# A change to a kernel

A Trainium2 kernel in Tile. Each change is traced through the code before it is run; then its result is given, and at the end why.

## The inputs

From the reference program:

~~~python
kernel_name = 'mk_xattn_seq_d4_seqx_r4_3fb1d8'
~~~

The reference program's inputs, by name, type and shape:

~~~text
x: float32 [16, 100, 512]
ctx_2048: float32 [16, 361, 512]
mask_Bx1xSxS2_ff0: float32 [16, 1, 100, 361]
mask_BxS2_bf1: bool [16, 361]
L0_xattn_Wq: float32 [512, 512]
L0_xattn_bq: float32 [512]
L0_xattn_Wk: float32 [512, 128]
L0_xattn_bk: float32 [128]
L0_xattn_Wv: float32 [512, 128]
L0_xattn_bv: float32 [128]
L0_xattn_Wo: float32 [512, 512]
L0_xattn_bo: float32 [512]
L0_xattn_gamma: float32 [512]
L0_xattn_beta: float32 [512]
L1_xattn_ln1_w: float32 [512]
L1_xattn_ln1_b: float32 [512]
L1_xattn_ln2_w: float32 [512]
L1_xattn_ln2_b: float32 [512]
L1_xattn_maa_x: float32 [512]
L1_xattn_maa_w1: float32 [512, 160]
L1_xattn_maa_w2: float32 [5, 32, 512]
L1_xattn_maa_stack: float32 [1, 5, 512]
L1_xattn_time_decay: float32 [512]
L1_xattn_td_w1: float32 [512, 64]
L1_xattn_td_w2: float32 [64, 512]
L1_xattn_u: float32 [32, 16, 1]
L1_xattn_Wr: float32 [512, 512]
L1_xattn_Wk: float32 [512, 512]
L1_xattn_Wv: float32 [512, 512]
L1_xattn_Wg: float32 [512, 512]
L1_xattn_Wo: float32 [512, 512]
L1_xattn_gn_w: float32 [512]
L1_xattn_gn_b: float32 [512]
L1_xattn_ffn_maa_k: float32 [512]
L1_xattn_ffn_maa_r: float32 [512]
L1_xattn_Wfk: float32 [512, 512]
L1_xattn_Wfr: float32 [512, 512]
L1_xattn_Wfv: float32 [512, 512]
L2_xattn_ln1_w: float32 [512]
L2_xattn_ln1_b: float32 [512]
L2_xattn_q_w: float32 [512, 512]
L2_xattn_q_b: float32 [512]
L2_xattn_k_w: float32 [512, 512]
L2_xattn_k_b: float32 [512]
L2_xattn_v_w: float32 [512, 512]
L2_xattn_v_b: float32 [512]
L2_xattn_cproj_w: float32 [512, 512]
L2_xattn_cproj_b: float32 [512]
L2_xattn_ln2_w: float32 [512]
L2_xattn_ln2_b: float32 [512]
L2_xattn_fc_w: float32 [512, 2048]
L2_xattn_fc_b: float32 [2048]
L2_xattn_proj_w: float32 [2048, 512]
L2_xattn_proj_b: float32 [512]
L3_xattn_ln1_w: float32 [512]
L3_xattn_ln1_b: float32 [512]
L3_xattn_ln2_w: float32 [512]
L3_xattn_ln2_b: float32 [512]
L3_xattn_maa_x: float32 [512]
L3_xattn_maa_w1: float32 [512, 160]
L3_xattn_maa_w2: float32 [5, 32, 512]
L3_xattn_maa_stack: float32 [1, 5, 512]
L3_xattn_time_decay: float32 [512]
L3_xattn_td_w1: float32 [512, 64]
L3_xattn_td_w2: float32 [64, 512]
L3_xattn_u: float32 [32, 16, 1]
L3_xattn_Wr: float32 [512, 512]
L3_xattn_Wk: float32 [512, 512]
L3_xattn_Wv: float32 [512, 512]
L3_xattn_Wg: float32 [512, 512]
L3_xattn_Wo: float32 [512, 512]
L3_xattn_gn_w: float32 [512]
L3_xattn_gn_b: float32 [512]
L3_xattn_ffn_maa_k: float32 [512]
L3_xattn_ffn_maa_r: float32 [512]
L3_xattn_Wfk: float32 [512, 512]
L3_xattn_Wfr: float32 [512, 512]
L3_xattn_Wfv: float32 [512, 512]
~~~

## The kernel

This version passes the check below. Parts that the changes do not touch are left out, as marked.

~~~python
from contextlib import ExitStack
from itertools import cycle
import concourse.bass as bass
import concourse.tile as tile
from concourse import mybir
from concourse.masks import make_identity
from concourse._compat import with_exitstack
F32 = mybir.dt.float32
U8 = mybir.dt.uint8
AF = mybir.ActivationFunctionType
ALU = mybir.AluOpType
AX = mybir.AxisListType
B, L, E, S2 = 16, 100, 512, 361
NC = E // 128
G = 4
NG = B // G
T = G * L
# ... lines 18 to 27 left out
def xattn_sequence(ctx: ExitStack, tc: tile.TileContext, d: dict, out: bass.AP):
    nc = tc.nc
    PSUM = bass.MemoryType.PSUM
    const = ctx.enter_context(tc.tile_pool(name="const", bufs=1))
    xpool = ctx.enter_context(tc.tile_pool(name="xres", bufs=1))
    wring = ctx.enter_context(tc.tile_pool(name="wring", bufs=5))
    def psum_bank(es, name, bufs):
        pool = es.enter_context(tc.tile_pool(name=name, bufs=bufs, space=PSUM))
        return lambda n: pool.tile([128, 512], F32, tag="mm", name=n)
# ... lines 37 to 56 left out
    def mm(**kw):
        pin(nc.tensor.matmul(**kw))
    def turn(out, in_, ident):
        pin(nc.tensor.transpose(out, in_, ident))
    def project_pinned(ps, lhs, rhs, n=NC):
        for c in range(n):
            mm(out=ps, lhsT=lhs(c), rhs=rhs(c), start=(c == 0), stop=(c == n - 1))
    class Filler:
        def __init__(self):
            self.pieces, self.later, self.open, self.closed, self.slot = [], [], None, None, 0
        def add(self, us, slot, fn, then=None, delay=1, chain=None):
# ... lines 68 to 107 left out
        def carry(self, slots):
            self.pieces = [(us, s - slots, *rest) for us, s, *rest in self.pieces]
            self.later = [(s - slots, fn) for s, fn in self.later]
            self.closed = None if self.closed is None else self.closed - slots
# ... lines 112 to 115 left out
    class Slots:
        def __init__(self, banks):
            self.now, self.due, self.turns, self.readers = 0, {}, cycle(banks), {}
        def defer(self, k, fn):
            todo = [fn]
            once = lambda: todo and todo.pop()()
            self.due.setdefault(self.now + k, []).append(once)
            return once
        def begin(self):
            for fn in self.due.pop(self.now, []):
                fn()
        def bank(self):
            t = next(self.turns)
            self.readers.pop(id(t), lambda: None)()
            return t
        def read_later(self, bank, fn):
            once = self.readers[id(bank)] = self.defer(1, fn)
            return once
    ident = const.tile([128, 128], F32, name="ident")
    make_identity(nc, ident)
# ... lines 136 to 138 left out
    nc.vector.tensor_reduce(heads8, ident.rearrange("p (h j) -> p h j", j=16), AX.X, ALU.add)
    xb = [xpool.tile([L, E], F32, tag=f"x{b}", name=f"x{b}") for b in range(B)]
    def ln_stats(pool, rows, eps, name, vector=nc.vector, gpsimd=nc.gpsimd):
        n = len(rows)
# ... lines 143 to 145 left out
        for i, row in enumerate(rows):
            st = pool.tile([L, 6], F32, tag="st", name=f"st_{name}_{i}")
            vector.bn_stats(out=st, in_=row)
            vector.bn_aggr(out=mv[:, i, :], in_=st)
        gpsimd.tensor_scalar(ve, mv[:, :, 1], eps, None, ALU.add)
        gpsimd.tensor_tensor(rstd, ve, mhalf[:L, :n], ALU.pow)
        return mv, rstd
    def ln_to_channels(pool, g, w, bb, dst, eps, name, bank):
        rows = [xb[g * G + i] for i in range(G)]
        mv, rstd = ln_stats(pool, rows, eps, name)
        xn = []
        for i in range(G):
            t = pool.tile([L, E], F32, tag="xn", bufs=G + 1, name=f"xn_{name}_{i}")
            nc.vector.tensor_scalar(
                t, rows[i], mv[:, i, 0:1], rstd[:, i : i + 1], ALU.subtract, ALU.mult
            )
            xn.append(t)
        for c in range(NC):
            ps = bank(f"lnT_{name}_{c}")
            for i in range(G):
                nc.tensor.transpose(
                    ps[:, i * L : (i + 1) * L], xn[i][:, c * 128 : (c + 1) * 128], ident[:L, :L]
# ... lines 168 to 172 left out
    def layer0(next_weights):
        with ExitStack() as es:
            one = es.enter_context(tc.tile_pool(name="l0_one", bufs=1))
# ... lines 176 to 184 left out
            rows = one.tile([L, 3, E], F32, name="l0_rows")
# ... lines 186 to 188 left out
            i32 = ident.rearrange("p (r s) -> p s r", s=32)
# ... lines 190 to 193 left out
            nms = [one.tile([L, 4, 128], F32, name=f"nm{i}") for i in range(2)]
# ... lines 195 to 211 left out
            def chain(fill, us, slot, ps, lhs, rhs, then, n=NC, delay=1):
                bank_of = []
                key = object()
                def step(c):
                    if c == 0:
                        bank_of.append(ps())
                    mm(out=bank_of[0][1], lhsT=lhs(c), rhs=rhs(c), start=(c == 0), stop=(c == n - 1))
# ... lines 219 to 253 left out
            def values(fill, b, slot=0):
                vb = []
                key = object()
                def step(j):
                    if j == 0:
                        vb.append(bank(f"v_{b}"))
                    k0 = KEYS[j][0]
                    project_pinned(
                        vb[0][:KW, j * 128 : (j + 1) * 128],
                        lambda c: live[b]["ct"][:, c, k0 : k0 + KW], lambda c: wv[:, c, :],
                    )
                def then():
                    v = vb[0][:KW, : 3 * 128].rearrange("p (j r h s) -> p h j r s", j=3, h=2, s=16)
# ... lines 267 to 271 left out
            def turn_mask(fill, b, slot=0):
                mt = []
                def step():
                    mt.append(bank(f"mT_{b}"))
                    for j, (k0, _) in enumerate(KEYS):
                        turn(mt[0][:KW, j * L : (j + 1) * L], live[b]["mask"][:, k0 : k0 + KW], ident[:L, :L])
# ... lines 278 to 282 left out
            def maxima(b, x):
                par, q = x // 4, x % 4
                mask, kz = live[b]["mask"], live[b]["kz"]
                nm, qz = nms[b % 2], qzs[b // G]
                sl = slice(b % G * L, (b % G + 1) * L)
                ss = [score() for r in range(4)]
                for r in BURST:
                    rs = slice(32 * r, 32 * r + 32)
                    mm(
                        out=ss[r][:L, :S2], lhsT=qz[rs, q, sl], rhs=kz[rs, par, :],
                        start=True, stop=True,
                    )
                for r in range(4):
                    junk = two.tile([L, S2], F32, tag="junk", bufs=1, name=f"junk_{b}_{par}_{q}_{r}")
                    col = 32 * r + par
                    vector.tensor_tensor_reduce(
                        out=junk, in0=ss[r][:L, :S2], in1=mask, scale=-1.0, scalar=FLT_MAX,
                        op0=ALU.add, op1=ALU.min, accum_out=nm[:, q, col : col + 1],
                    )
            def turn_maxima(b):
                ps = bank(f"nmT_{b}")
                for q in BURST:
                    turn(ps[:, q * L : (q + 1) * L], nms[b % 2][:, q, :], ident[:L, :L])
# ... lines 306 to 308 left out
            def weights(fill, b, k):
# ... lines 310 to 312 left out
                sl = slice(b % G * L, (b % G + 1) * L)
                pt = t["pt"][k] = two.tile([KW, 4, T], F32, tag="pt", bufs=7, name=f"pt0_{b}_{k}")
                st = [score() for r in range(4)]
                for r in BURST:
                    rs = slice(32 * r, 32 * r + 32)
                    mm(
                        out=st[r][:KW, :T], lhsT=t["kz"][rs, par, k0 : k0 + KW],
                        rhs=qzs[b // G][rs, :, sl], start=True, stop=False,
                    )
                for r in range(4):
                    rs = slice(32 * r, 32 * r + 32)
                    mm(
                        out=st[r][:KW, :T], lhsT=msel[rs, par, :], rhs=t["nx"][rs, :],
                        start=False, stop=True,
                    )
                for r in range(4):
                    vector.tensor_tensor(
                        pt[:, r, :].rearrange("p (q t) -> p q t", t=L),
                        st[r][:KW, :T].rearrange("p (q t) -> p q t", t=L),
                        t["maskT"][:, j, None, :].to_broadcast([KW, 4, L]), ALU.add,
# ... lines 333 to 343 left out
            def attend(fill, b, k, slot):
                par, j = k // 3, k % 3
                n = KEYS[j][1]
                def step():
                    if k == 0:
                        live[b]["acc"] = ps_acc.tile([128, 512], F32, tag="acc", name=f"acc_{b}")
                    for r in range(4):
                        rs = slice(32 * r, 32 * r + 32)
                        mm(
                            out=live[b]["acc"][rs, :T], lhsT=vzs[b % 2][:n, j, par, rs],
# ... lines 354 to 356 left out
            def sums(fill, b, par, slot):
                def step(q):
                    for r in range(4):
                        rs = slice(32 * r, 32 * r + 32)
                        mm(
                            out=live[b]["acc"][rs, T : T + L], lhsT=osel[:, 4 * par + q, :],
# ... lines 363 to 375 left out
            def divide(fill, b, slot):
                rb = []
                def step():
                    rb.append(bank(f"rb_{b}"))
                    for q in range(4):
                        mm(
# ... lines 382 to 384 left out
                def then():
                    y = live[b]["y"]
                    vector.tensor_tensor(y, rb[0][:, :T], y, ALU.mult)
                fill.add(1.0, slot, step, then, 1, object())
            def output(fill, b, slot):
# ... lines 390 to 398 left out
                def scaled():
                    v, mv, rstd = st["v"], st["mv"], st["rstd"]
                    vector.tensor_scalar(
                        v, v, mv[:, 0, 0:1], rstd[:, 0:1], ALU.subtract, ALU.mult
                    )
                    gpsimd.tensor_tensor(v, v, rows[:, 1, :], ALU.mult)
                    gpsimd.tensor_tensor(xb[b], v, rows[:, 2, :], ALU.add)
# ... lines 406 to 418 left out
            nc.sync.dma_start(out=rows, in_=d["L0_rows"].partition_broadcast(L))
            h8 = heads8.rearrange("p (r two) -> p two r", two=2)
            vector.tensor_reduce(par01, h8, AX.X, ALU.add)
            vector.tensor_scalar(bqs, bq, 0.25, None, ALU.mult)
            vector.tensor_scalar(kb, par01, bk, None, ALU.mult)
            m2 = one.tile([128, 2], F32, name="l0_m2")
            vector.tensor_reduce(m2, i32[:, 0:2, :], AX.X, ALU.add)
            vector.tensor_copy(msel, m2[:, :, None].to_broadcast([128, 2, KW]))
            for t in nms + vzs + [osel]:
                gpsimd.memset(t, 0.0)
            for i in range(8):
                gpsimd.memset(osel[:, i, i : i + 1], 1.0)
                vector.tensor_copy(
                    rsel[:, i % 4, :].rearrange("p (r h c) -> p h r c", h=2, c=16)[:, i // 4],
                    i32[:, i, :, None].to_broadcast([128, 4, 16]),
# ... lines 434 to 451 left out
            project_pinned(ps[:L, :], lambda q: bv.to_broadcast([128, L]), lambda q: wo[:, q, :])
            vector.tensor_tensor(rows[:, 0, :], ps[:L, :], rows[:, 0, :], ALU.add)
            ORDER = ["S0", "S1", "T0", "S2", "T1", "S3", "T2", "S4", "T3", "S5", "T4", "S6", "T5", "S7"]
            for b in range(B):
# ... lines 456 to 461 left out
                gpsimd.tensor_tensor(xb[b], xb[b], rows[:, 0, :], ALU.add)
# ... lines 463 to 480 left out
                if bi < 3 and g + 1 < NG:
                    for q in ((0, 1), (2,), (3,))[bi]:
                        queries(fill, g + 1, q, 4)
                share = fill.total() / len(ORDER)
                due = 0.0
                for slot, (kind, i) in enumerate(ORDER):
                    fill.slot = slot
                    if kind == "T":
                        weights(fill, b, int(i))
                    elif more:
                        maxima(b + 1, int(i))
                    if slot == 0:
                        fill.close()
                        turn_maxima(b)
                    due = fill.run(slot, due + share)
                fill.carry(len(ORDER))
                if b == 1:
                    next_weights()
            attend(fill, B - 1, 5, 0)
            sums(fill, B - 1, 0, 0)
            sums(fill, B - 1, 1, 0)
            divide(fill, B - 1, 1)
            output(fill, B - 1, 2)
            for slot in range(8):
                fill.run(slot, 100.0)
            fill.drain()
    def rwkv_vecs(pool, n):
        t = pool.tile([128, len(RWKV_VECS), NC], F32, tag="vec", name=f"vec_{n}")
        nc.sync.dma_start(out=t, in_=d[f"L{n}_vec"])
        return {k: t[:, i, :] for i, k in enumerate(RWKV_VECS)}
    def rwkv(n, ws, next_weights, last):
        with ExitStack() as es:
            one = es.enter_context(tc.tile_pool(name=f"l{n}a_one", bufs=1))
            two = es.enter_context(tc.tile_pool(name=f"l{n}a_two", bufs=2))
            dram = es.enter_context(
# ... lines 516 to 524 stand in the diff
            w2a = one.tile([128, E], F32, name="maa_w2a")
            nc.sync.dma_start(out=w2a, in_=d[f"L{n}_maa_w2"][0:128, :])
            w2b = one.tile([96, E], F32, name="td_maa_w2")
            nc.sync.dma_start(out=w2b[:64], in_=d[f"L{n}_td_w2"])
            nc.sync.dma_start(out=w2b[64:], in_=d[f"L{n}_maa_w2"][128:160, :])
            td1 = one.tile([128, NC, 64], F32, name="td_w1")
            nc.sync.dma_start(out=td1, in_=d[f"L{n}_td_w1"].rearrange("(c p) n -> p c n", p=128))
            st01 = one.tile([128, NC, B, 2], F32, name="st01")
            nc.sync.dma_start(out=st01, in_=d["st01"])
            s0 = two.tile([128, NC, B, 16], F32, tag="xm", bufs=3, name="s0")
            nc.sync.dma_start(out=s0, in_=d["s0"])
            for k in ("Wk", "Wv", "Wr", "Wg", "Wo"):
                if k not in ws:
                    ws[k] = load_w(d[f"L{n}_{k}"], f"l{n}_{k}")
            gwb = one.tile([128, 2, NC], F32, name="gwb")
            nc.vector.tensor_scalar(gwb[:, 0, :], vec["gn_w"], 0.5, None, ALU.mult)
            nc.vector.tensor_scalar(gwb[:, 1, :], vec["gn_b"], 0.5, None, ALU.mult)
            eps = one.tile([128, 1], F32, name="eps")
            nc.gpsimd.memset(eps, 1e-5)
            ones = one.tile([128, 128], F32, name="ones")
            nc.vector.tensor_copy(
                ones.rearrange("p (h i) -> p h i", i=16),
                heads8[:, :, None].to_broadcast([128, 8, 16]),
            )
            mean = one.tile([128, 128], F32, name="mean")
# ... lines 550 to 563 stand in the diff
            gat = one.tile([128, 4, 32], F32, name="gat")
            nc.gpsimd.memset(gat, 0.0)
            for jg in range(4):
                nc.vector.tensor_copy(
                    gat[:, jg, :].rearrange("p (h g q) -> p g q h", g=4, q=4)[:, jg],
                    heads8.rearrange("p (q h) -> p q h", h=2),
                )
                nc.vector.tensor_tensor(
                    gat[:, jg, :].rearrange("p (h j) -> p h j", j=16),
                    gat[:, jg, :].rearrange("p (h j) -> p h j", j=16),
                    share[:, :, None].to_broadcast([128, 2, 16]), ALU.add,
                )
            s0r = one.tile([128, 4, NC, 4, B], F32, name="s0r")
            for r in range(4):
                rs = slice(32 * r, 32 * r + 32)
                ps = slots.bank()
                for c in range(NC):
                    for jq in range(4):
                        mm(
                            out=ps[32 * jq : 32 * jq + 32, c * 64 : (c + 1) * 64], lhsT=ident[rs, rs],
                            rhs=s0[rs, c].rearrange("p b (g q) -> p q g b", q=4)[:, jq],
                            start=True, stop=True,
                        )
                scalar.copy(s0r[:, r].rearrange("p c g b -> p (c g b)"), ps[:, : NC * 64])
            steps = lambda t: t.rearrange("p (b t) -> p b t", t=L)
            stage = lambda name: two.tile([128, 512], F32, tag="stage", bufs=6, name=name)
            put = {}
            pieces = []
            begun = []
            added = {g: [] for g in range(NG)}
            cm = {}
            nws = {}
            def following(u):
                return next(
# ... lines 598 to 605 left out
            def through(tag):
                while any(p[3] == tag for p in pieces):
                    take(following(1 << 20))
            def ln_apply(st, rows, xn, nm):
                def root():
                    ve = two.tile([L, G], F32, tag="ve", name=f"ve_{nm}")
                    rstd = st["rstd"] = two.tile([L, G], F32, tag="rstd", name=f"rstd_{nm}")
                    shift = st["shift"] = two.tile([L, G], F32, tag="shift", name=f"shift_{nm}")
                    gpsimd.tensor_scalar(ve, st["mv"][:, :, 1], 1e-5, None, ALU.add)
                    gpsimd.tensor_tensor(rstd, ve, mhalf[:L, :G], ALU.pow)
                    gpsimd.tensor_tensor(ve, st["mv"][:, :, 0], rstd, ALU.mult)
                    gpsimd.tensor_scalar(shift, ve, -1.0, None, ALU.mult)
                def normed(i):
                    t = stage(f"xn_{nm}_{i}")
                    scalar.activation(
                        t[:L, :], rows[i], AF.Identity, bias=st["shift"][:, i : i + 1],
                        scale=st["rstd"][:, i : i + 1],
                    )
                    xn.append(t)
                return root, normed
            def chain(us, slot, tag, before, ps, lhs, rhs, read):
                bank = []
                def half(i):
                    if i == 0:
                        for fn in before:
                            fn()
                        bank.append(slots.bank())
                        begun.append(second)
                    else:
                        begun.clear()
                    for c in (2 * i, 2 * i + 1):
                        mm(out=ps(bank[0]), lhsT=lhs(c), rhs=rhs(c), start=(c == 0), stop=(c == NC - 1))
                    if i:
                        read(bank[0])
# ... lines 640 to 653 stand in the diff
                xa = lambda c: st["ext"][:, c, :, 1 : L + 1]
                def stats(i):
                    if i == 0:
                        st["mv"] = two.tile([L, G, 2], F32, tag="mv", name=f"mv_a{nm}")
                    bn = two.tile([L, 6], F32, tag="st", name=f"st_a{nm}_{i}")
                    vector.bn_stats(out=bn, in_=rows[i])
                    vector.bn_aggr(out=st["mv"][:, i, :], in_=bn)
                def tiles():
                    if "ext" not in st:
                        st["ext"] = two.tile([128, NC, G, L + 1], F32, tag="ext", bufs=1, name=f"ext_{nm}")
                        gpsimd.tensor_copy(st["ext"][:, :, :, 0], st01[:, :, g * G : (g + 1) * G, 1])
                        st["sx"] = two.tile([128, NC, T], F32, tag="sx", bufs=1, name=f"sx_{nm}")
                        st["xm"] = two.tile([128, NC, T], F32, tag="xm", bufs=3, name=f"xm_{nm}")
                        st["z0"] = two.tile([128, T], F32, tag="z0", bufs=1, name=f"z0_{nm}")
                        st["tz"] = two.tile([96, T], F32, tag="tz", bufs=1, name=f"tz_{nm}")
                root, normed = ln_apply(st, rows, xn, f"a{nm}")
                def turned(c):
                    tiles()
                    ps = slots.bank()
                    for i in range(G):
                        turn(
                            ps[:, i * L : (i + 1) * L], xn[i][:L, c * 128 : (c + 1) * 128], ident[:L, :L]
                        )
                    scalar.activation(
                        xa(c), steps(ps[:, :T]), AF.Identity,
                        bias=vec["ln1_b"][:, c : c + 1], scale=vec["ln1_w"][:, c : c + 1],
                    )
                    sx = st["sx"]
                    gpsimd.tensor_tensor(
                        steps(sx[:, c, :]), st["ext"][:, c, :, 0:L], xa(c), ALU.subtract
                    )
                    def mix_x():
                        t = two.tile([128, T], F32, tag="tm", bufs=4, name=f"sm_{nm}_{c}")
                        scalar.mul(t, sx[:, c, :], vec["maa_x"][:, c : c + 1])
                        gpsimd.tensor_tensor(steps(st["xm"][:, c, :]), steps(t), xa(c), ALU.add)
                    soon.append(slots.defer(1, mix_x))
                def inner(lo, hi):
                    p0, z = (0, "z0") if lo == 0 else (64, "tz")
                    rs = slice(p0, p0 + hi - lo)
                    chain(
                        2.7, late, None, soon, lambda ps: ps[rs, :T], lambda c: w1[:, c, lo:hi],
                        lambda c: st["xm"][:, c, :],
                        lambda ps: scalar.activation(st[z][rs, :], ps[rs, :T], AF.Tanh),
                    )
                def mixed(f, c):
                    if c == 0:
                        xj[f] = two.tile([128, NC, T], F32, tag="xm", bufs=3, name=f"xj_{nm}_{f}")
                    ps = slots.bank()
                    cols = slice(c * 128, (c + 1) * 128)
                    rs = slice(32 * f, 32 * f + 32) if f < 4 else slice(64, 96)
                    w, z = (w2a, st["z0"]) if f < 4 else (w2b, st["tz"])
                    mm(out=ps[:, :T], lhsT=w[rs, cols], rhs=z[rs, :], start=True, stop=True)
                    def read():
                        tm = two.tile([128, T], F32, tag="tm", bufs=4, name=f"tm_{nm}_{f}_{c}")
                        vector.scalar_tensor_tensor(
                            tm, ps[:, :T], vec[f"stack{f}"][:, c : c + 1], st["sx"][:, c, :], ALU.add, ALU.mult
                        )
                        gpsimd.tensor_tensor(steps(xj[f][:, c, :]), steps(tm), xa(c), ALU.add)
                    mixes[f].append(slots.read_later(ps, read))
                def linear(f, w, co, read, tag):
                    before = mixes[f] if f >= 0 else soon
                    x = lambda c: xj[f][:, c, :] if f >= 0 else st["xm"][:, c, :]
                    chain(2.7, late, tag, before, lambda ps: ps[:, :T],
                          lambda c: w[:, c, co * 128 : (co + 1) * 128], x, read)
                def plain(f, w, t, co):
                    def read(ps):
                        out = stage(f"{t}_{nm}_{co}")
# ... lines 721 to 729 left out
                def decay(co):
                    ps = slots.bank()
                    mm(
# ... lines 733 to 735 left out
                    ew = two.tile([128, T], F32, tag="tm", bufs=4, name=f"ew_{nm}_{co}")
# ... lines 737 to 739 left out
                    wd = stage(f"wd_{nm}_{co}")[:, :T]
                    gpsimd.memset(steps(wd)[:, :, 0:1], 0.0)
                    scalar.activation(steps(wd)[:, :, 1:L], steps(ew)[:, :, 0 : L - 1], AF.Exp, scale=-1.0)
                    store("w", co, wd)
                def gate(co):
                    def read(ps):
                        th = two.tile([128, T], F32, tag="tm", bufs=4, name=f"th_{nm}_{co}")
                        scalar.activation(th, ps[:, :T], AF.Tanh, scale=0.5)
                        def product():
                            g2 = stage(f"g2_{nm}_{co}")[:, :T]
                            vector.scalar_tensor_tensor(g2, th, 1.0, ps[:, :T], ALU.add, ALU.mult)
                            store("g", co, g2)
                        slots.read_later(ps, product)
# ... lines 753 to 787 left out
            def channels(g, slot):
                nm = f"{n}b_{g}"
                st, xn, soon = {}, [], []
                def stats(i):
                    if i == 0:
                        for fn in added[g]:
                            fn()
                        st["mv"] = two.tile([L, G, 2], F32, tag="mv", name=f"mv_{nm}")
                    bn = two.tile([L, 6], F32, tag="st", name=f"st_{nm}_{i}")
                    vector.bn_stats(out=bn, in_=xb[g * G + i])
                    vector.bn_aggr(out=st["mv"][:, i, :], in_=bn)
                def turned(c):
                    if c == 0:
                        st["ext"] = two.tile([128, NC, G, L + 1], F32, tag="ext", bufs=1, name=f"ext_{nm}")
                        gpsimd.tensor_copy(st["ext"][:, :, :, 0], st01[:, :, g * G : (g + 1) * G, 0])
                        st["sx"] = two.tile([128, NC, T], F32, tag="sx", bufs=1, name=f"sx_{nm}")
                        for k in ("xk", "xr"):
                            st[k] = two.tile([128, NC, T], F32, tag="xm", bufs=3, name=f"{k}_{nm}")
                    ps = slots.bank()
                    for i in range(G):
                        turn(ps[:, i * L : (i + 1) * L], xn[i][:L, c * 128 : (c + 1) * 128], ident[:L, :L])
                    xc = st["ext"][:, c, :, 1 : L + 1]
                    scalar.activation(
                        xc, steps(ps[:, :T]), AF.Identity,
                        bias=vec["ln2_b"][:, c : c + 1], scale=vec["ln2_w"][:, c : c + 1],
                    )
                    gpsimd.tensor_tensor(
                        steps(st["sx"][:, c, :]), st["ext"][:, c, :, 0:L], xc, ALU.subtract
                    )
                    def mix():
                        for k, m in (("xk", "ffn_maa_k"), ("xr", "ffn_maa_r")):
                            t = two.tile([128, T], F32, tag="tm", bufs=4, name=f"m{k}_{nm}_{c}")
                            scalar.mul(t, st["sx"][:, c, :], vec[m][:, c : c + 1])
                            gpsimd.tensor_tensor(steps(st[k][:, c, :]), steps(t), xc, ALU.add)
                    soon.append(slots.defer(1, mix))
# ... lines 823 to 829 stand in the diff
                    chain(
                        2.7, slot, None, soon, lambda ps: ps[:, :T],
                        lambda c: cm["Wfk"][:, c, co * 128 : (co + 1) * 128], lambda c: st["xk"][:, c, :], read,
                    )
                def gates_of(i):
                    def read(ps):
                        st[i] = stage(f"th_{nm}_{i}")[:L, :]
                        scalar.activation(st[i], ps[:L, :], AF.Tanh, scale=0.5)
                    chain(
                        3.45, slot, None, [], lambda ps: ps[:L, :],
                        lambda c: st["xr"][:, c, i * L : (i + 1) * L], lambda c: cm["Wfr"][:, c, :], read,
                    )
                def values(i):
                    b = g * G + i
                    def read(ps):
                        def add():
                            th = st[i]
                            vector.scalar_tensor_tensor(th, th, 1.0, ps[:L, :], ALU.add, ALU.mult)
                            vector.scalar_tensor_tensor(xb[b], th, 0.5, xb[b], ALU.mult, ALU.add)
                            if last:
                                nc.sync.dma_start(out=out[b], in_=xb[b])
                        slots.read_later(ps, add)
                    chain(
                        3.45, slot, None, [], lambda ps: ps[:L, :],
                        lambda c: st["kk"][:, c, i * L : (i + 1) * L], lambda c: cm["Wfv"][:, c, :], read,
                    )
                def written(fn):
                    rest, pieces[:] = pieces[:], []
                    fn()
                    got, pieces[:] = pieces[:], rest
                    return got
                some = lambda fn, n: written(lambda: [piece(0.01, lambda i=i: fn(i), slot) for i in range(n)])
                root, normed = ln_apply(st, [xb[g * G + i] for i in range(G)], xn, nm)
                return {
                    "stats": some(stats, G) + written(lambda: piece(0.01, root, slot)),
                    "normed": some(normed, G),
                    "turned": written(lambda: [piece(0.45, lambda c=c: turned(c), slot) for c in range(NC)]),
                    "first": written(lambda: [keys(co) for co in range(NC)] + [gates_of(0), values(0)]),
                    "second": written(lambda: [gates_of(1), values(1), gates_of(2), gates_of(3)]),
                    "third": written(lambda: values(2)),
                    "fourth": written(lambda: values(3)),
                }
            def channel_stream(groups, slot):
                got = []
                parts = [channels(g, slot) for g in groups]
                for k in ("stats", "normed", "turned"):
                    got += parts[0][k]
                for p, q in zip(parts, parts[1:] + [{"stats": [], "normed": [], "turned": []}]):
                    got += p["first"] + q["stats"] + p["second"] + q["normed"]
                    got += p["third"] + q["turned"] + p["fourth"]
                return got
            chunks = {}
            products = {}
            def enter(C):
                g, c = C // NC, C % NC
                through(("in", g))
# ... lines 886 to 892 stand in the diff
                rep = chunks[C]["rep"][rp] = {}
                for t in ("k", "w", "r"):
                    rep[t] = two.tile([128, 2, T], F32, tag=f"{t}rep", bufs=3, name=f"{t}r_{n}_{C}_{rp}")
# ... lines 896 to 902 stand in the diff
                if part == 0:
                    t["rk"] = two.tile([128, T], F32, tag="rk", bufs=1, name=f"rk_{n}_{C}")
                    scalar.mul(t["k"], t["k"], vec["u"][:, c : c + 1])
                    gpsimd.tensor_tensor(t["rk"], t["r"], t["k"], ALU.mult)
                elif part == 1:
                    ps = slots.bank()
                    mm(out=ps[:, :T], lhsT=ones, rhs=t["rk"], start=True, stop=True)
                    t["bonus"] = slots.read_later(
                        ps, lambda: vector.tensor_tensor(t["rk"], ps[:, :T], t["v"], ALU.mult)
                    )
                else:
                    t["bonus"]()
                    for r in range(4):
                        rs = slice(32 * r, 32 * r + 32)
# ... lines 917 to 938 stand in the diff
                    ALU.mult,
                )
# ... lines 941 to 951 stand in the diff
                for r in range(4):
                    mm(
                        out=acc[32 * r : 32 * r + 32, :T], lhsT=gat[:, jg, :],
                        rhs=products[2 * p + r // 2][:, r % 2, :], start=False, stop=(jg == 3),
                    )
                for u in (2 * p, 2 * p + 1):
                    del products[u]
                if jg == 3:
                    norm(C)
            def norm(C):
                t, c = chunks[C], C % NC
                og = t["og"] = two.tile([128, T], F32, tag="og", bufs=1, name=f"og_{n}_{C}")
                sq = two.tile([128, T], F32, tag="sq", bufs=1, name=f"sq_{n}_{C}")
                scalar.copy(og, acc[:, :T])
                scalar.activation(sq, acc[:, :T], AF.Square)
                def variance():
                    ps = slots.bank()
                    mm(out=ps[:, :T], lhsT=mean, rhs=sq, start=True, stop=True)
                    scalar.activation(sq, ps[:, :T], AF.Ln, bias=eps, scale=1.0)
                    scalar.activation(sq, sq, AF.Exp, scale=-0.5)
                def scaled():
                    scalar.activation(
                        og, og, AF.Identity, bias=gwb[:, 1, c : c + 1], scale=gwb[:, 0, c : c + 1]
                    )
                parts = (
                    variance, lambda: gpsimd.tensor_tensor(og, og, sq, ALU.mult), scaled,
                    lambda: gpsimd.tensor_tensor(t["g"], t["g"], og, ALU.mult),
                )
                t["norm"] = [slots.defer(2 + i, fn) for i, fn in enumerate(parts)]
            def gates(C):
                g, c = C // NC, C % NC
# ... lines 983 to 989 stand in the diff
                for i in range(G):
                    x = xb[g * G + i]
                    def read(ps, x=x):
                        added[g].append(
                            slots.read_later(ps, lambda: vector.tensor_tensor(x, ps[:L, :], x, ALU.add))
                        )
                    chain(
                        3.45, slot, ("wo", g), before, lambda ps: ps[:L, :],
                        lambda c, i=i: chunks[NC * g + c]["g"][:, i * L : (i + 1) * L],
                        lambda c: ws["Wo"][:, c, :], read,
                    )
                pieces.extend(rest)
            UNITS = 32 * NG
            u, due = -42, 0.0
            while u < UNITS + 6 or pieces or slots.due:
                slots.now = u
                g = (u + 10) // 32
                if u % 32 == 22 and g + 1 < NG:
                    projections(g + 1, u + 7)
                elif u % 32 == 22 and g + 1 == NG:
                    pieces.extend(channel_stream(range(NG - 1), u + 7))
                elif u % 32 == 0 and u > 0:
                    if u == UNITS:
                        for i in range(len(pieces) - 4, len(pieces)):
                            pieces[i] = (pieces[i][0], u + 8, *pieces[i][2:])
                        rest = channel_stream([NG - 1], u + 8)
                        pieces[len(pieces) - 4 : len(pieces) - 4] = rest[: G + 1]
                        pieces.extend(rest[G + 1 :])
                    output(g - 1, u + 7)
                if u == UNITS - 32 - 3:
                    cm.update(load(n, "Wfk", "Wfr", "Wfv"))
# ... lines 1021 to 1028 stand in the diff
                if unit:
                    scan(u)
                C, at = u // 8 + 1, u % 8
                if 0 <= C < NC * NG:
                    if at == 4:
                        enter(C)
                    elif at == 6:
                        repeat(C, 1)
                        bonus(C, 0)
                    elif at == 7:
                        bonus(C, 1)
                C = u // 8
                if 0 <= C < NC * NG and at == 2:
                    bonus(C, 2)
                if 0 < C <= NC * NG and at == 4:
                    gates(C - 1)
                if u % 2 and 0 <= (u - 3) // 2 < UNITS // 2:
                    gather((u - 3) // 2)
                due = min(due, 0.0) + (2.5 if 0 <= u < 29 else 2.95 if u < UNITS - 32 else 3.9)
                due -= 0.45 * (u % 2) + 0.7 * (at in (2, 7)) if unit else 0.0
                for p in [p for p in pieces if p[0] == 0 and p[1] <= u]:
                    take(p)
                while due > 0:
                    p = following(u)
                    if p is None:
                        break
                    due -= take(p)
                u += 1
            return nws
    def l2_vecs(pool):
        t = pool.tile([128, len(L2_VECS), NC], F32, tag="vec2", name="vec2")
        nc.sync.dma_start(out=t, in_=d["L2_vec"])
        return {k: t[:, i, :] for i, k in enumerate(L2_VECS)}
    def layer2_attention(ws, next_weights):
        with ExitStack() as es:
            one = es.enter_context(tc.tile_pool(name="l2a_one", bufs=1))
# ... lines 1065 to 1081 left out
            for i in range(2):
                nm = one.tile([L, NC, 128], F32, name=f"nm2_{i}")
                nc.gpsimd.memset(nm, 0.0)
                nms.append(nm)
# ... lines 1086 to 1095 left out
            def normed(g):
                rows = [xb[g * G + i] for i in range(G)]
                mv, rstd = ln_stats(two, rows, 1e-5, f"l2a_{g}")
                xn = []
                for i in range(G):
                    t = two.tile([L, E], F32, tag="xn", bufs=G, name=f"xn_l2a_{g}_{i}")
                    nc.vector.tensor_scalar(
                        t, rows[i], mv[:, i, 0:1], rstd[:, i : i + 1], ALU.subtract, ALU.mult
# ... lines 1104 to 1106 left out
            def turn_rows(g, c):
                xn, yT = yTs[g]
                ps = bank(f"lnT_l2a_{g}_{c}")
                for i in range(G):
                    turn(
                        ps[:, i * L : (i + 1) * L], xn[i][:, c * 128 : (c + 1) * 128], ident[:L, :L]
# ... lines 1113 to 1117 left out
            def queries(g, co):
# ... lines 1119 to 1125 left out
                nc.vector.tensor_scalar(
                    qTs[g][:, co, :], ps[:, :T], vec["q_b"][:, co : co + 1], scale, ALU.add, ALU.mult
                )
            def masks(b):
# ... lines 1130 to 1132 left out
                nc.vector.tensor_reduce(some[:, 0:1], m8, AX.X, ALU.max)
                nc.vector.tensor_scalar(some[:, 1:2], some[:, 0:1], FLT_MAX, None, ALU.mult)
                t["mask"] = two.tile([L, S2], F32, tag="mask", name=f"mask2_{b}")
                nc.vector.tensor_scalar(
                    t["mask"], m8[:L], 1.0, some[:L, 1:2], ALU.subtract, ALU.mult
                )
                t["kmask"] = two.tile([KW, 3], F32, tag="kmask", bufs=3, name=f"kmask_{b}")
                nc.vector.tensor_scalar(
                    t["kmask"], m8T[:, :, b], 1.0, some[:KW, 1:2], ALU.subtract, ALU.mult
                )
                t["kbias"] = two.tile([128, NC], F32, tag="kbias", name=f"kbias_{b}")
                nc.vector.tensor_scalar(t["kbias"], vec["k_b"], some[:, 0:1], None, ALU.mult)
# ... lines 1145 to 1166 left out
            def maxima(b, c):
                t, qT = live[b], qTs[b // G]
                sl = slice(b % G * L, (b % G + 1) * L)
                ss = [score() for r in range(4)]
                for r in BURST:
                    rs = slice(32 * r, 32 * r + 32)
                    mm(
                        out=ss[r][:L, :S2], lhsT=qT[rs, c, sl], rhs=t["kT"][rs, c, :],
# ... lines 1175 to 1183 left out
            def turn_maxima(b):
                ps = misc(f"nmT2_{b}")
                for c in BURST:
                    turn(ps[:, c * L : (c + 1) * L], nms[b % 2][:, c, :], ident[:L, :L])
                live[b]["nx"] = two.tile([128, T], F32, tag="nx", bufs=1, name=f"nx_{b}")
                nc.scalar.copy(live[b]["nx"], ps[:, :T])
            def weights(b, j):
                t, qT = live[b], qTs[b // G]
                k0 = KEYS[j][0]
                sl = slice(b % G * L, (b % G + 1) * L)
                st = [score() for r in range(4)]
                for r in BURST:
                    rs = slice(32 * r, 32 * r + 32)
                    mm(out=st[r][:KW, :T], lhsT=ones[rs, :], rhs=t["nx"][rs, :], start=True, stop=False)
                for c in range(NC):
                    for r in range(4):
                        rs = slice(32 * r, 32 * r + 32)
                        mm(
                            out=st[r][:KW, c * L : (c + 1) * L], lhsT=t["kT"][rs, c, k0 : k0 + KW],
                            rhs=qT[rs, c, sl], start=False, stop=(c == NC - 1),
# ... lines 1204 to 1216 left out
            def attend(b):
                t = live[b]
                acc = t["acc"] = ps_acc.tile([128, 512], F32, tag="acc", name=f"av2_{b}")
                for c in range(NC):
                    for j, (_, n) in enumerate(KEYS):
                        for r in range(4):
                            h0 = 32 * r
                            mm(
# ... lines 1225 to 1229 left out
            def divide(b):
                t = live[b]
                sm = misc(f"sum2_{b}")
                for r in range(4):
                    mm(
# ... lines 1235 to 1239 left out
                nc.vector.tensor_tensor(y, t["acc"][:, :T], y, ALU.mult)
# ... lines 1241 to 1252 left out
            for j, (k0, _) in enumerate(KEYS):
                turn(ps[:KW, j * B : (j + 1) * B], mfr[:, k0 : k0 + KW], ident[:B, :B])
# ... lines 1255 to 1270 left out
            project_pinned(
                ps[:L, :], lambda c: vec["v_b"][:, c : c + 1].to_broadcast([128, L]),
# ... lines 1273 to 1323 left out
    def layer2_ffn(fc, next_weights):
        with ExitStack() as es:
            one = es.enter_context(tc.tile_pool(name="l2b_one", bufs=1))
# ... lines 1327 to 1375 left out
def kernel(**inputs):
# ... lines 1377 to 1381 left out
    def chunks(v):
# ... lines 1383 to 1398 left out
    a["L0_vec"] = np.concatenate([bq, chunks(get(p + "bk")), chunks(get(p + "bv"))], axis=1)
    a["L0_rows"] = np.stack([get(p + "bo"), get(p + "gamma"), get(p + "beta")])
    for n in (1, 3):
# ... lines 1402 to 1408 left out
        a[f"L{n}_vec"] = np.stack(
            [
                chunks(stack[0, int(k[5:])] if k.startswith("stack") else get(p + k).reshape(E))
# ... lines 1412 to 1418 left out
    a["L2_vec"] = np.stack([chunks(get(p + k)) for k in L2_VECS], axis=1)
    a["L2_fc_b"] = chunks(get(p + "fc_b"))
# ... lines 1421 to 1431 left out
~~~

## The check

Each version is built for the chip and then run in the instruction-level simulator with its race detector on. The run must end, and the outputs must be finite and agree with the reference within bounds. A version can fail by a data race, a semaphore race, a deadlock, NaN or inf, wrong values, a read of memory that it has not written, or a refusal by the build. The simulator fills memory that was never written with NaN and refuses most reads of bytes that still belong to an earlier tile. Tile gives a tile its slot at its first write; tiles of one tag take their slots in the order in which the code first writes them, while other ready work may be reordered; a deadlock over slots is found when the kernel is built.

## Change 1, to the kernel above

~~~diff
--- before.py
+++ after.py
@@ -516,9 +516,8 @@
                 tc.tile_pool(name=f"l{n}a_dram", bufs=2, space=bass.MemoryType.DRAM)
             )
             psum = es.enter_context(tc.tile_pool(name=f"l{n}a_ps", bufs=1, space=PSUM))
-            vbs = [psum.tile([128, 2, 512], F32, name=f"vb{i}") for i in range(2)]
             acc = psum.tile([128, 512], F32, name="acc")
-            slots = Slots([psum.tile([128, 512], F32, name=f"mm{i}") for i in range(3)])
+            slots = Slots([psum.tile([128, 512], F32, name=f"mm{i}") for i in range(7)])
             vec = rwkv_vecs(one, n)
             w1 = one.tile([128, NC, 160], F32, name="maa_w1")
             nc.sync.dma_start(out=w1, in_=d[f"L{n}_maa_w1"].rearrange("(c p) n -> p c n", p=128))
@@ -550,14 +549,6 @@
             nc.vector.tensor_scalar(mean, ones, 1.0 / 16, None, ALU.mult)
             center = one.tile([128, 128], F32, name="center")
             nc.vector.tensor_tensor(center, ident, mean, ALU.subtract)
-            fold = one.tile([128, 32], F32, name="fold")
-            nc.vector.tensor_reduce(fold, ident.rearrange("p (r s) -> p s r", s=32), AX.X, ALU.add)
-            sel = one.tile([128, 16, 32], F32, name="sel")
-            for j in range(16):
-                nc.vector.tensor_copy(
-                    sel[:, j, :].rearrange("p (h i) -> p h i", i=16),
-                    fold.rearrange("p (h j) -> p h j", j=16)[:, :, j : j + 1].to_broadcast([128, 2, 16]),
-                )
             share = one.tile([128, 2], F32, name="share")
             nc.vector.tensor_reduce(share, heads8.rearrange("p (q h) -> p h q", h=2), AX.X, ALU.add)
             nc.vector.tensor_scalar(share, share, -1.0 / 16, None, ALU.mult)
@@ -640,14 +631,22 @@
                 second = lambda: half(1)
                 piece(us / 2, lambda: half(0), slot, tag)
                 piece(us / 2, second, slot, tag)
+            def in_rows(g, t, c):
+                if t == "v":
+                    n0 = 1 + c * 128 * T
+                    rows = put[g]["v"][n0 : n0 + 128 * T].rearrange("(p r t) -> p r t", r=4, t=T)
+                else:
+                    rows = put[g][t][c]
+                return rows.rearrange("p r t -> r p t")
             def projections(g, base):
                 nm = f"{n}_{g}"
                 to = put[g] = {
-                    t: dram.tile([NC, 4, 32, T], F32, tag=t, name=f"d{t}_{nm}")
-                    for t in ("k", "v", "r", "w", "g")
+                    t: dram.tile([NC, 32, 4, T], F32, tag=t, name=f"d{t}_{nm}")
+                    for t in ("k", "r", "w", "g")
                 }
+                to["v"] = dram.tile([NC * 128 * T + 1], F32, tag="v", name=f"dv_{nm}")
                 def store(t, c, tile):
-                    nc.scalar.dma_start(out=to[t][c].rearrange("r p t -> (r p) t"), in_=tile)
+                    nc.scalar.dma_start(out=in_rows(g, t, c), in_=tile)
                 rows = [xb[g * G + i] for i in range(G)]
                 st, xn, xj = {}, [], {}
                 soon, mixes = [], {f: [] for f in range(5)}
@@ -823,7 +822,7 @@
                 def keys(co):
                     def read(ps):
                         if co == 0:
-                            st["kk"] = two.tile([128, NC, T], F32, tag="kk", bufs=1, name=f"kk_{nm}")
+                            st["kk"] = two.tile([128, NC, T], F32, tag="xm", bufs=3, name=f"kk_{nm}")
                         rl = two.tile([128, T], F32, tag="tm", bufs=4, name=f"rl_{nm}_{co}")
                         scalar.activation(rl, ps[:, :T], AF.Relu)
                         scalar.activation(st["kk"][:, co, :], rl, AF.Square)
@@ -886,7 +885,7 @@
                 t = chunks[C] = {"rep": {}}
                 for k, bufs in (("v", 2), ("k", 1), ("r", 1)):
                     t[k] = two.tile([128, T], F32, tag=f"{k}c", bufs=bufs, name=f"{k}c_{n}_{C}")
-                    nc.sync.dma_start(out=t[k], in_=put[g][k][c].rearrange("r p t -> (r p) t"))
+                    nc.sync.dma_start(out=t[k], in_=in_rows(g, k, c))
                 repeat(C, 0)
             def repeat(C, rp):
                 g, c = C // NC, C % NC
@@ -896,7 +895,7 @@
                     for jq in range(4):
                         nc.sync.dma_start(
                             out=rep[t][32 * jq : 32 * jq + 32],
-                            in_=put[g][t][c, 2 * rp : 2 * rp + 2].rearrange("r p t -> p r t"),
+                            in_=put[g][t][c, :, 2 * rp : 2 * rp + 2, :],
                         )
             def bonus(C, part):
                 t, c = chunks[C], C % NC
@@ -917,22 +916,29 @@
                         mm(out=acc[rs, :T], lhsT=center[:, rs], rhs=t["rk"], start=True, stop=False)
             def where(u):
                 return u // 8, u % 8 // 2, u % 2
-            def spread(u):
+            def fetch(u):
                 C, jg, rp = where(u)
-                p4 = vbs[u % 2][:, :, :T].rearrange("p r (b t) -> p r b t", t=L)
-                for i in range(2):
-                    rs = slice(64 * rp + 32 * i, 64 * rp + 32 * i + 32)
-                    mm(
-                        out=p4[:, i, :, 1:L], lhsT=sel[rs, 4 * jg : 4 * jg + 4, :].rearrange("p q m -> p (q m)"),
-                        rhs=steps(chunks[C]["v"][rs, :])[:, :, 0 : L - 1], start=True, stop=True,
-                    )
+                g, c = C // NC, C % NC
+                a = products[u] = two.tile([128, 2, T], F32, tag="a", bufs=6, name=f"a_{n}_{u}")
+                v = put[g]["v"]
+                for jq in range(4):
+                    n0 = ((c * 32 + 4 * jg + jq) * 4 + 2 * rp) * T
+                    nc.sync.dma_start(
+                        out=a[32 * jq : 32 * jq + 32],
+                        in_=bass.AP(
+                            v.tensor, v.offset + n0, [[64 * T, 2], [0, 16], [1, 2 * T]]
+                        ),
+                    )
+            def first(u):
+                C, jg, rp = where(u)
                 g = C // NC
                 scalar.copy(
-                    p4[:, :, :, 0], s0r[:, 2 * rp : 2 * rp + 2, C % NC, jg, g * G : (g + 1) * G]
+                    products[u].rearrange("p r (b t) -> p r b t", t=L)[:, :, :, 0],
+                    s0r[:, 2 * rp : 2 * rp + 2, C % NC, jg, g * G : (g + 1) * G],
                 )
             def product(u):
                 C, jg, rp = where(u)
-                p4 = vbs[u % 2][:, :, :T].rearrange("p r (b t) -> p r b t", t=L)
+                p4 = products[u].rearrange("p r (b t) -> p r b t", t=L)
                 vector.tensor_tensor(
                     p4[:, :, :, 1:L], p4[:, :, :, 1:L],
                     chunks[C]["rep"][rp]["k"].rearrange("p r (b t) -> p r b t", t=L)[:, :, :, 0 : L - 1],
@@ -941,11 +947,9 @@
             def scan(u):
                 C, jg, rp = where(u)
                 rep = chunks[C]["rep"][rp]
-                a = products[u] = two.tile([128, 2, T], F32, tag="a", bufs=4, name=f"a_{n}_{u}")
+                a = products[u]
                 for i in range(2):
-                    vector.tensor_tensor_scan(
-                        a[:, i, :], rep["w"][:, i, :], vbs[u % 2][:, i, :T], 0.0, ALU.mult, ALU.add
-                    )
+                    vector.tensor_tensor_scan(a[:, i, :], rep["w"][:, i, :], a[:, i, :], 0.0, ALU.mult, ALU.add)
                 gpsimd.tensor_tensor(a, a, rep["r"], ALU.mult)
             def gather(p):
                 C, jg = p // 4, p % 4
@@ -983,7 +987,7 @@
                 if c == 0 and g:
                     through(("wo", g - 1))
                 chunks[C]["g"] = two.tile([128, T], F32, tag="gc", bufs=5, name=f"gc_{n}_{C}")
-                nc.sync.dma_start(out=chunks[C]["g"], in_=put[g]["g"][c].rearrange("r p t -> (r p) t"))
+                nc.sync.dma_start(out=chunks[C]["g"], in_=in_rows(g, "g", c))
             def output(g, slot):
                 rest, pieces[:] = pieces[:], []
                 before = [lambda: [fn() for c in range(NC) for fn in chunks[NC * g + c]["norm"]]]
@@ -1021,8 +1025,10 @@
                 if u >= UNITS and not nws and not any(p[3] == ("wo", NG - 1) for p in pieces):
                     nws.update(next_weights())
                 unit = 0 <= u < UNITS
+                if 0 <= u + 2 < UNITS:
+                    fetch(u + 2)
                 if 0 <= u + 1 < UNITS:
-                    spread(u + 1)
+                    first(u + 1)
                 if unit:
                     product(u)
                 slots.begin()
~~~

### Trace

1. The hunks in order.
- PSUM: `vbs` (2 tiles of 2 banks) goes; `slots` grows from 3 to 7 banks.
- `fold` and `sel` go.
- `in_rows` is new; DRAM tiles k, r, w, g become `[NC, 32, 4, T]`; v becomes flat, `NC * 128 * T + 1` elements, data from offset 1; `store` writes through `in_rows`.
- `kk` moves from tag "kk" (bufs=1) to tag "xm" (bufs=3).
- `enter` loads v, k, r through `in_rows`.
- `repeat` slices `[c, :, 2 * rp : 2 * rp + 2, :]`.
- `spread` becomes `fetch` (4 DMAs into tile `a`, tag "a", bufs=6) and `first` (a ScalarE copy into `a`); `product` works on `products[u]`.
- `scan` runs in place on `a`.
- `gates` loads through `in_rows`.
- The loop calls `fetch(u + 2)` and `first(u + 1)`.

2. PSUM space: `acc` 1 bank plus 7 slot banks is 8 of 8, as before (4 + 1 + 3). No printed line names `vbs`, `sel` or `fold` afterwards.

3. Layout. `in_rows` gives `r p t` over a `p r t` store, so SBUF partition 32r + p lands at element (p·4 + r)·T of chunk c, plus 1 for v. Store and load use the same view. `repeat` reads shape [32, 2, T], matching `rep[t][32 * jq : 32 * jq + 32]`, and selects rows r = 2rp, 2rp+1 of each p, as the old `p r t` view did.

4. Does `fetch` bring the values `spread` made? Old: output partition 32jq + 16h + i took v at p = 16h + 4jg + jq of row tile 2rp + i2, column t−1 into column t. New: `n0 = ((c * 32 + 4 * jg + jq) * 4 + 2 * rp) * T`, dims `[[64 * T, 2], [0, 16], [1, 2 * T]]`. A step of 64T is 16 values of p, which is h; step 0 repeats over i; the run of 2T covers r = 2rp and 2rp+1. Stored value (p, r, t) sits at 1 + (…)T + t, so run position t holds v[t−1]. The shift is right. Positions with t % 100 = 0 hold a foreign element, and `first` overwrites exactly those with `s0r`. The Trainium skill, DMA: Bandwidth & Descriptors, allows a source that repeats; the destination names each element once.

5. Bounds. Last trip: c = 3, jg = 3, jq = 3, rp = 1: n0 = ((96 + 15)·4 + 2)·400 = 178400; plus 25600 plus 799 gives 204799, inside 204801 elements.

6. Who writes the first element of each run? The run starts at n0, one element before its own data.
- c = 0, jg = 0, jq = 0, rp = 0, h = 0: n0 = 0. The stores cover 1 to 204800, since `n0 = 1 + c * 128 * T`. No printed line writes element 0 of `to["v"]`.
- c = 1, same indices: n0 = 51200, the last element of chunk 0, written by `store("v", 0, ...)`.
- Middle trip u = 13 (c = 1, jg = 2, rp = 1), jq = 0: n0 = ((32 + 8)·4 + 2)·400 = 64800, inside chunk 1's range 51201 to 102400.
So `fetch(0)`, `fetch(32)`, `fetch(64)` and `fetch(96)` each read one unwritten DRAM word into `a[0:16, 0, 0]`.

7. What follows from that word? In the first RWKV layer the word holds the NaN fill. `first` replaces it before any arithmetic: `product` touches only `1:L`, and `scan(0)` at u = 0 follows `first(0)` at u = −1 on the same tile. No NaN reaches a result. The read itself remains one of memory never written. For g = 2 the tile `dv_{n}_2` never writes element 0 under its own name either; the check fails reads of unwritten memory. Whether the refusal covers this DRAM word moved by a DMA is not shown by a printed line.

8. Are the v stores traced before `fetch`? `fetch(0)` is called at u = −2; `enter(0)` with `through(("in", 0))` runs at u = −4 (at = 4, C = 0). `fetch(32)` at u = 30 follows `enter(4)` at u = 28. The AP is built on `v.tensor`, and the stores precede it in program order. The tags on the v pieces lie in left-out lines; `enter` loads v right after the same `through`.

9. Tag "a", 6 slots. At loop u, `fetch(u + 2)` writes a new tile. `gather((u - 3) // 2)` at odd u frees units u−3 and u−2, later in the same trip. At u = 3, `fetch(5)` finds units 0 to 4 live and takes the sixth slot; `gather(0)` then frees 0 and 1. At u = 4 units 2 to 6 are live; at u = 5 units 2 to 7, six again. Each new tile waits only on a `gather` traced earlier, so no cycle forms here.

10. Tag "xm", 3 slots, with `kk`. Group p holds `xk`, `xr`, then `kk` at `keys(0)`: three live. In `channel_stream` the next group's `turned` stands between `values(2)` and `values(3)`. `xk` of p is last read in "first", `xr` in `gates_of(3)` in "second", so the next `xk` and `xr` take those slots while `kk` of p stays for `values(3)`. The next `kk` is written in the next "first", after `p["fourth"]`. The count is three throughout. The first stream starts at u = 86, when g = 3 = NG − 1, and is queued behind the projections of g = 3 added at u = 54; the picking rule `following` is partly left out.

11. In-place scan: `a[:, i, :]` is output and second input with identical patterns. Both inputs, `rep["w"]` and `a`, are now in SBUF and start at partition 0, so the quadrant hang does not apply. `product` has two SBUF inputs from partition 0 as well. Its VectorE neighbour `scan` reads what `product` wrote, on one tile whose dependency Tile tracks.

12. SBUF: tag "a" grows by 2 × 3200 = 6400 bytes; "kk" frees 6400, `sel` 2048 and `fold` 128. The total shrinks by 2176 bytes.

13. Weighing. Layout, bounds, banks and slot counts close. The one open fault is step 6: on every schedule `fetch(0)` reads element 0 of `to["v"]`, which nothing writes, and the same happens at g = 1, 2 and 3. It is met at u = −2 of the first RWKV layer. If the simulator lets the word through, `first` hides it and the run passes. The forecast is a failure for reading unwritten memory.

Verdict before the run: it reads memory that it has not written, or goes out of bounds (chance of passing: 42 in 100).

### Result

The version produced NaN or inf.

~~~text
NonfiniteError: dv_1_0_5428 has 16 nan elements, 0.0625%
~~~

## Trying a fix

Step 6 found this fault. `dv_1_0` is the v tile of n = 1, g = 0; 16 NaN are 0.0625% of the 2 * 16 * 800 = 25600 elements one `fetch` DMA reads, so element 0 came through the step of 0. A finite word must be stored there, for every group.

~~~diff
--- before.py
+++ after.py
@@ -648,4 +648,8 @@
                 def store(t, c, tile):
                     nc.scalar.dma_start(out=in_rows(g, t, c), in_=tile)
+                    if t == "v" and c == 0:
+                        nc.scalar.dma_start(
+                            out=to["v"][0:1].rearrange("(o n) -> o n", o=1), in_=eps[0:1, :]
+                        )
                 rows = [xb[g * G + i] for i in range(G)]
                 st, xn, xj = {}, [], {}
~~~

Each v tile gets element 0 from `eps`, finite, and `first` still overwrites every copy of it. The write follows the first chunk's store. Space and banks stay. What remains are later faults that the NaN stop hid: order between DRAM stores and the hand-built source, and the longer run after it. Chance of passing: 77 in 100.

The patched version passed the check.

The run confirms that the unwritten word was the only fault that the check met; the patched version was not run on a chip. The patch cures the read by writing the word before `fetch`, at one small DMA per group, and keeps the change whole. By the code no result changes.

## Why change 1 failed

Under this check, most reads need memory that has been written, also where the value is thrown away. The read one element early comes from the shift: `fetch` starts each run a step before its own data, and only the run at the head of the tile starts on the pad word, which no store covers.

The earlier kernel had no such read, since `spread` took columns `0 : L - 1` of a loaded tile.

By the code, only the checker objects: `product` touches only `1:L`, and `first` overwrites column 0 with `s0r` before `scan` reads it. This was not run on a chip.

The trace in hindsight. Step 6 decided it: `n0 = 0` against stores covering 1 to 204800. The forecast of step 13 and the verdict named the class as a read of unwritten memory, while the run reported that same word as NaN or inf.

Step 7 left open whether the simulator objects to an unwritten DRAM word moved by a DMA. For the word of `dv_1_0` it does, which closes the escape that step 13 allowed. The tiles at g = 2 and 3 were never run without a written element 0, since the patched version writes it for every group.

Step 8 rested on left-out piece tags and step 10 on the partly printed `following`. The patched version keeps those lines and passes, so they hold in the simulator. The trace named no second fault.

To carry over. When a shift by one step is made by padding a DRAM tile and starting a DMA's run one element early, find the line that writes the pad element in every tile. The simulator rejects the NaN fill at the DMA's source even where a later copy overwrites it.
